# A change to a kernel

A Trainium2 kernel in raw Bass. Each change is traced through the code before it is run; then its result is given, and at the end why.

## The kernel

This version passes the check below. Parts that the changes do not touch are left out, as marked.

~~~python
import concourse.bass as bass
from concourse import mybir
from contextlib import ExitStack
def mixed_block_kernel(nc, x, ids, ctx_t, wqkv_t, wo_t, wr_t, wexp, ln1, ln2, decay, decay_row, bonus, w1_t, w2_t, out):
    F = mybir.dt.float32
    R = mybir.dt.float32r
    BF = mybir.dt.bfloat16
    I32 = mybir.dt.int32
    U32 = mybir.dt.uint32
    ALU = mybir.AluOpType
    ACT = mybir.ActivationFunctionType
    AX = mybir.AxisListType.X
    P = 128
    D = 256
    KC = D // P
    N = x.shape[0]
    NT = N // P
    B = 4
    S = N // B
    TB = S // P
    NE_A = ctx_t.shape[1]
    H = 16
    HD = D // H
    NE = wexp.shape[0]
    INTER = 512
    IC = INTER // P
    WE = wexp.shape[2]
# ... lines 28 to 31 left out
    EPS = 1e-5
    MAGIC = 12582912.0
    BIG = 1e30
    ctx = ExitStack()
    with ctx:
        base = ctx.enter_context(ExitStack())
        def sb(scope, name, shape, dt=F):
            return scope.enter_context(nc.sbuf_tensor(name, shape, dt))
# ... lines 40 to 46 left out
        wo = sb(base, "wo", [P, KC, D])
        wr = sb(base, "wr", [P, KC, NE])
        w1q = sb(base, "w1q", [P, KC, F1], BF)
        w2q = sb(base, "w2q", [P, FC, D], BF)
        ident = sb(base, "ident", [P, P])
        ident_b = sb(base, "ident_b", [P, P], BF)
        earlier = sb(base, "earlier", [P, P], BF)
# ... lines 54 to 73 left out
        neghalf = sb(base, "neghalf", [P, 1])
        stat6 = sb(base, "stat6", [P, 2, 6])
        mv = sb(base, "mv", [P, 5, NT, 2])
        rs = sb(base, "rs", [P, 5, NT])
        rs_tmp = sb(base, "rs_tmp", [P, 5, NT, 3])
        rs_qkv = sb(base, "rs_qkv", [P, NT])
        logit = sb(base, "logit", [P, NT, NE])
# ... lines 81 to 103 left out
        incl_i = sb(base, "incl_i", [P, NE], I32)
        slot_tok = sb(base, "slot_tok", [P, NSE], I32)
        wabs = sb(base, "wabs", [P, 2])
        wmean = sb(base, "wmean", [P, 2])
        wscale = sb(base, "wscale", [P, 2])
# ... lines 109 to 116 stand in the diff
        w2_raw = we_hi[:, WE + KC * F1:WE + KC * F1 + FC * D].bitcast(F)
        scope_a = ExitStack()
        ctx_hi = sb(scope_a, "ctx_hi", [P, KC, NE_A * D], R)
        ctx_lo = sb(scope_a, "ctx_lo", [P, KC, NE_A * D], R)
        a_h = sb(scope_a, "a_h", [P, 2, D])
        a_hi = sb(scope_a, "a_hi", [P, 2, KC, P], R)
        a_lo = sb(scope_a, "a_lo", [P, 2, KC, P], R)
        a_u = sb(scope_a, "a_u", [P, 2, D])
        a_sig = sb(scope_a, "a_sig", [P, 2, D])
        a_act = sb(scope_a, "a_act", [P, 2, D])
        a_acthi = sb(scope_a, "a_acthi", [P, 2, KC, P], R)
# ... lines 128 to 147 stand in the diff
        scope_q.close()
        scope_e = ExitStack()
        o_t = sb(scope_e, "o_t", [P, H // 4, S])
        h_tok = sb(scope_e, "h_tok", [P, 2, D])
        ho_t = sb(scope_e, "ho_t", [P, 2, KC, P])
        x2_n = sb(scope_e, "x2_n", [P, 2, D])
        x2_t = sb(scope_e, "x2_t", [P, 2, KC, P])
        scope_e.close()
        scope_b.close()
# ... lines 157 to 191 left out
        bank = [ctx.enter_context(nc.psum_tensor(f"bank{i}", [P, 512], F)) for i in range(8)]
        qk_dram = nc.dram_tensor("qk_dram", (B, 2, 2, D, S), F, kind="Internal").ap()
        xn_dram = nc.dram_tensor("xn_dram", (N, D), F, kind="Internal").ap()
# ... lines 195 to 200 left out
        in_expert = [sem(f"in_expert{i}") for i in range(RING)]
        split_done = sem("split_done")
# ... lines 203 to 206 left out
        stats_in = [sem(f"stats_in{i}") for i in range(5)]
        rstd_in = [sem(f"rstd_in{i}") for i in range(5)]
# ... lines 209 to 239 left out
        pack_in = [sem(f"pack_in{b}") for b in range(B)]
        pack_ones = sem("pack_ones")
        b_v = sem("b_v")
        b_vaug = sem("b_vaug")
        s_done = sem("s_done")
        max_done = sem("max_done")
        nm_tr = sem("nm_tr")
        nm_row = sem("nm_row")
        nm_in = [sem(f"nm_in{b}") for b in range(B)]
        st_done = sem("st_done")
        exp_done = sem("exp_done")
        mask_done = sem("mask_done")
        av_done = sem("av_done")
        o_copied = sem("o_copied")
        ep_ot = sem("ep_ot")
        ep_h = sem("ep_h")
        ep_ht = sem("ep_ht")
        ep_htc = sem("ep_htc")
        ep_wo = sem("ep_wo")
        ep_xn = sem("ep_xn")
        ep_xt = sem("ep_xt")
        ep_xtc = sem("ep_xtc")
        ep_lg = sem("ep_lg")
        ep_lgc = sem("ep_lgc")
        x12_in = sem("x12_in")
        xn_out = [sem(f"xn_out{i}") for i in range(2)]
# ... lines 266 to 307 left out
        d_gr = sem("d_gr")
        d_gtr = sem("d_gtr")
        d_gtc = sem("d_gtc")
        d_down = sem("d_down")
# ... lines 312 to 338 stand in the diff
        def values_of(b):
            return ctx_sb[:, :, b * S:(b + 1) * S]
        def keys_of(b):
            return bank[KEY_BANK[b]][:, :].rearrange("p (k t) -> p k t", k=KC)
        @block.sync
        def _(sp):
            xv = x.rearrange("(i p) d -> p i d", p=P)
            sp.dma_start(x_sb[:, 0:2, :], xv[:, 0:2, :]).then_inc(in_x[0], 16)
            sp.dma_start(ctx_sb[:, :, :], ctx_t.rearrange("(k p) e f -> p k (e f)", p=P)).then_inc(in_ctx, 16)
            sp.dma_start(ids_sb[:, :], ids).then_inc(in_small, 16)
            sp.dma_start(x_sb[:, 2:NT, :], xv[:, 2:NT, :]).then_inc(in_x[1], 16)
            for dst, src in ((ln1_sb, ln1), (ln2_row, ln2.to_broadcast([P, D])), (decay_sb, decay), (w_row, decay_row), (bonus_sb, bonus)):
                sp.dma_start(dst[:, :], src).then_inc(in_small, 16)
            sp.dma_start(wqkv[:, :, :], wqkv_t.rearrange("(k p) n -> p k n", p=P)).then_inc(in_attn_w, 16)
            sp.dma_start(wo[:, :, :], wo_t.rearrange("(k p) n -> p k n", p=P)).then_inc(in_attn_w, 16)
            sp.dma_start(wr[:, :, :], wr_t.rearrange("(k p) n -> p k n", p=P)).then_inc(in_attn_w, 16)
            sp.dma_start(w1_raw.rearrange("p (k n) -> p k n", k=KC), w1_t.rearrange("k p n -> p k n")).then_inc(in_ffn_w, 16)
            sp.dma_start(w2_raw.rearrange("p (k n) -> p k n", k=FC), w2_t.rearrange("k p n -> p k n")).then_inc(in_ffn_w, 16)
# ... lines 357 to 368 stand in the diff
                    for odd in range(2):
# ... lines 370 to 376 stand in the diff
                    sp.dma_start(qk_dram[b, qk].rearrange("l (k p) n -> p l k n", p=P),
                                 qk_parts[:, qk, :, :, :].bitcast(F)).then_inc(parts_out[b], 16)
            def store_max(b):
# ... lines 380 to 400 stand in the diff
                sp.wait_ge(m_y, done + 1)
                load_expert(e)
            for i in range(NT):
                sp.wait_ge(d_out, i + 1)
                sp.dma_start(out[i * P:(i + 1) * P, :], x_out[:, i % 2, :]).then_inc(out_done[i % 2], 16)
            for u in range(2):
                sp.wait_ge(out_done[u], 16 * (NT // 2))
        @block.gpsimd
        def _(pool):
            g = nc.gpsimd
            chain = [0]
            def link(ins):
                chain[0] += 1
                ins.then_inc(pool_chain, 1)
                pool.wait_ge(pool_chain, chain[0])
            def rsqrt(kind, i):
                pool.wait_ge(stats_in[kind], i + 1)
# ... lines 418 to 421 left out
            g.affine_select(out=ident[:, :], in_=ident[:, :], compare_op=ALU.not_equal, fill=1.0,
                            base=0, pattern=[[-1, P]], channel_multiplier=1).then_inc(consts, 1)
            for i in range(2):
                rsqrt(0, i).then_inc(rstd_in[0], 1)
# ... lines 426 to 432 left out
            for i in range(2, NT):
                rsqrt(0, i).then_inc(rstd_in[0], 1)
# ... lines 435 to 452 left out
            link(g.affine_select(out=causal[:, P:2 * P], in_=causal[:, P:2 * P], compare_op=ALU.is_ge,
                                 fill=-BIG, base=0, pattern=[[-1, P]], channel_multiplier=1))
            pool.sem_inc(consts, 1)
            g.memset(k_pack[0][:, :, :].bitcast(F), 1.0).then_inc(pack_ones, 1)
# ... lines 457 to 461 left out
            for i in range(NT):
                pool.wait_ge(a_y_in, i + 1)
                link(g.tensor_tensor(x_sb[:, i, :], x_sb[:, i, :], a_y[:, i % 2, 0, :], ALU.add))
                g.tensor_tensor(x_sb[:, i, :], x_sb[:, i, :], a_y[:, i % 2, 1, :], ALU.add).then_inc(a_x, 1)
                link(rsqrt(1, i))
                link(g.tensor_tensor(rs_tmp[:, 1, i, 1:2], rs[:, 1, i:i + 1], rs[:, 1, i:i + 1], ALU.mult))
                link(g.tensor_tensor(rs_tmp[:, 1, i, 1:2], rs_tmp[:, 1, i, 1:2], mv[:, 1, i, 1:2], ALU.mult))
                link(g.tensor_scalar(rs_tmp[:, 1, i, 1:2], rs_tmp[:, 1, i, 1:2], EPS, 1.0, ALU.add, ALU.mult))
                link(g.tensor_tensor(rs_tmp[:, 1, i, 2:3], rs_tmp[:, 1, i, 1:2], neghalf[:, :], ALU.pow))
                g.tensor_tensor(rs_qkv[:, i:i + 1], rs[:, 1, i:i + 1], rs_tmp[:, 1, i, 2:3], ALU.mult)\
# ... lines 472 to 478 stand in the diff
                r = e % RING
                hi = we_hi[:, r * WE:(r + 1) * WE]
                lo = we_lo[:, r * WE:(r + 1) * WE]
# ... lines 482 to 507 stand in the diff
            for s in range(NSLOT):
                if s >= 2:
                    pool.wait_ge(xg_in[s % 2], 16 * (s // 2))
                g.indirect_dma_start(xg[:, s, :], None, xn_dram,
                                     bass.IndirectOffsetOnAxis(slot_tok[:, s:s + 1], 0)).then_inc(xg_in[s % 2], 16)
            for e in range(RING, NE):
                split_expert(e)
            pool.wait_ge(stats_in[2], NT)
            for i in range(NT):
                g.tensor_tensor(x_sb[:, i, :], x_sb[:, i, :], res[:, i, :], ALU.add).then_inc(x12_in, 1)
# ... lines 518 to 520 left out
            def gather(i):
                if i >= YB:
                    pool.wait_ge(stats_in[3], i - YB + 1)
# ... lines 524 to 527 left out
            def c_times_v(b):
# ... lines 529 to 531 left out
                if b >= 2:
                    pool.wait_ge(c_ytr, TB * (b - 1))
                g.tensor_tensor(e_v[:, b % 2, :, :], e, values_of(b), ALU.mult).then_inc(c_ev, 1)
            def d_round(step):
                if step < NT:
                    pool.wait_ge(d_inv, step + 1)
                    g.tensor_scalar(q_h[:, step % 2, :], q_h[:, step % 2, :], q_inv[:, step, 0:1], MAGIC,
                                    ALU.mult, ALU.add).then_inc(d_hr, 1)
# ... lines 540 to 568 left out
        def _(act):
# ... lines 570 to 584 left out
            def a_shares2(i):
# ... lines 586 to 588 left out
                for e in range(2):
                    last = a.activation(a_y[:, i % 2, e, :], bank[2][:, e * D:(e + 1) * D], ACT.Copy,
                                        scale=emask[:, e, i:i + 1])
                last.then_inc(a_y01, 1)
            def b_turned(i):
                act.wait_ge(b_tr, i + 1)
                a.activation(h_t[:, :, i * P:(i + 1) * P], bank[6][:, 0:D].rearrange("p (k n) -> p k n", k=KC),
                             ACT.Copy).then_inc(b_ht, 1)
            def b_high(m):
# ... lines 598 to 601 left out
                a.activation(qk_parts[:, qk, 0, :, :], bank[7][:, :].rearrange("p (k n) -> p k n", k=KC),
                             ACT.Copy, scale=(HD ** -0.5 if qk == 0 else 1.0)).then_inc(b_hi, 1)
# ... lines 604 to 607 left out
            for i in range(NT + 4):
# ... lines 609 to 613 left out
                if i < NT:
# ... lines 615 to 617 left out
                    a.activation(a_acthi[:, i % 2, :, :].rearrange("p k n -> p (k n)"), bank[5][:, 0:D],
                                 ACT.Copy).then_inc(a_hi2_in, 1)
# ... lines 620 to 622 left out
                    a_first(i + 2)
                if i < NT:
                    a_shares2(i)
                if 2 <= i < NT + 2:
                    b_turned(i - 2)
# ... lines 628 to 674 stand in the diff
                act.wait_ge(m_tr, s + 1)
                if not first:
                    act.wait_ge(m_u, s - 1)
                a.activation(xg_hi[:, u, :, :].rearrange("p k n -> p (k n)"), bank[0][:, 0:D],
                             ACT.Copy).then_inc(m_xhi, 1)
# ... lines 680 to 682 left out
            def m_ahigh(s, u):
                act.wait_ge(m_at, s + 1)
                a.activation(act_hi[:, u, :, :].rearrange("p k n -> p (k n)"), bank[5][:, :],
                             ACT.Copy).then_inc(m_ahi, 1)
            def m_result(s, u, first=False):
# ... lines 688 to 690 left out
                a.activation(y_sb[:, u, :], bank[6 + u][:, 0:D], ACT.Copy).then_inc(m_yc, 1)
# ... lines 692 to 755 left out
            def d_gelu_of(i):
# ... lines 757 to 759 left out
                for c in range(2):
                    act.wait_ge(d_up, 2 * i + c + 1)
                    a.activation(q_g[:, i % 3, c * 512:(c + 1) * 512], bank[2 + c][:, :], ACT.Gelu,
                                 scale=q_deq[:, i, 0:1]).then_inc(d_gelu, 1)
# ... lines 764 to 778 left out
        def _(dve):
            v = nc.vector
            chain = [0]
            def link(ins):
                chain[0] += 1
                ins.then_inc(dve_chain, 1)
                dve.wait_ge(dve_chain, chain[0])
# ... lines 786 to 858 left out
            def b_norm(i):
                dve.wait_ge(rstd_in[1], i + 1)
# ... lines 861 to 864 left out
            def b_low(m):
                qk = m % 2
                dve.wait_ge(b_hi, m + 1)
                v.scalar_tensor_tensor(qk_parts[:, qk, 1, :, :], bank[7][:, :].rearrange("p (k n) -> p k n", k=KC),
                                       HD ** -0.5 if qk == 0 else 1.0, qk_parts[:, qk, 0, :, :].bitcast(F),
                                       ALU.mult, ALU.subtract).then_inc(b_lo, 1)
            def quantise(step):
                j = step // 3
                raw, dst = ((w1_raw, w1q), (w2_raw, w2q))[j]
                if step % 3 == 0:
                    link(v.tensor_scalar(raw, raw, wscale[:, j:j + 1], MAGIC, ALU.mult, ALU.add))
                elif step % 3 == 1:
                    link(v.tensor_scalar(raw, raw, MAGIC + 1.0, MAGIC - 1.0, ALU.min, ALU.max))
                else:
                    last = v.tensor_scalar(dst[:, :, :].rearrange("p k n -> p (k n)"), raw, MAGIC, None, ALU.subtract)
                    if j == 1:
                        last.then_inc(w_quant, 1)
            def row_max(m):
                b, h = where(m)
# ... lines 884 to 893 stand in the diff
            a_low(0)
            a_low(1)
            for i in range(2, 4):
                stats(0, i, x_sb[:, i, :])
# ... lines 898 to 900 left out
            for i in range(NT + 4):
# ... lines 902 to 923 left out
                if i == 1:
                    dve.wait_ge(in_ffn_w, 32)
                    v.tensor_reduce(wabs[:, 0:1], w1_raw, AX, ALU.add, apply_absolute_value=True)
                    v.tensor_reduce(wabs[:, 1:2], w2_raw, AX, ALU.add, apply_absolute_value=True).then_inc(w_abs_in, 1)
# ... lines 928 to 931 left out
            def ep_norm(i):
                t = i % TB
                dve.wait_ge(ep_ot, i + 1)
                o = ep_banks(i)[0][:, :].rearrange("p (h c) -> p h c", h=H)
                link(v.reciprocal(rden[:, t, :], o[:, :, HD]))
                if i >= 2:
                    dve.wait_ge(ep_ht, i - 1)
                v.tensor_tensor(h_tok[:, t, :].rearrange("p (h d) -> p h d", h=H), o[:, :, 0:HD],
                                rden[:, t, :].unsqueeze(2).to_broadcast([P, H, HD]), ALU.mult).then_inc(ep_h, 1)
            def ep_add(i):
                dve.wait_ge(ep_wo, i + 1)
                link(v.tensor_tensor(res[:, i, :], ep_banks(i)[1][:, D:2 * D], res[:, i, :], ALU.add))
                link(v.bn_stats(stat6[:, i % 2, :], res[:, i, :]))
                v.bn_aggr(mv[:, 2, i, :], stat6[:, i % 2, :]).then_inc(stats_in[2], 1)
            def ep_rms(i):
                dve.wait_ge(rstd_in[2], i + 1)
                if i >= 2:
                    dve.wait_ge(ep_xt, i - 1)
                    dve.wait_ge(xn_out[i % 2], 16 * (i // 2))
                v.scalar_tensor_tensor(x2_n[:, i % 2, :], res[:, i, :], rs[:, 2, i:i + 1], ln2_row[:, :],
# ... lines 952 to 988 stand in the diff
                last = v.tensor_copy(sel_f[:, c, :], top8i[:, :, c])
            link(last)
            for c in range(2):
                last = v.tensor_tensor(onehot[:, c, :, :], iota_e[:, :, :],
                                       sel_f[:, c, :].unsqueeze(2).to_broadcast([P, NT, NE]), ALU.is_equal)
            link(last)
            v.tensor_tensor(picked[:, 0:NT, :], onehot[:, 0, :, :], onehot[:, 1, :, :], ALU.add).then_inc(picked_in, 1)
# ... lines 996 to 1016 left out
            for c in range(2):
# ... lines 1018 to 1021 left out
                v.tensor_tensor(slot_val[:, c, :, :], slot_eq[:, c, :, :],
                                tok_no[:, :].unsqueeze(2).to_broadcast([P, NT, NSE]), ALU.mult).then_inc(route_oh, 1)
# ... lines 1024 to 1100 left out
            def c_result(i):
                dve.wait_ge(c_guess, i + 1)
                r, low = c_rec[:, i % 2, :], c_low[:, i % 2, :]
# ... lines 1104 to 1161 left out
        def _(pe):
            t_ = nc.tensor
# ... lines 1164 to 1167 left out
            def transpose_d(dst, src, chunks=KC, idt=None):
                for k in range(chunks):
                    last = t_.transpose(dst[:, k * P:(k + 1) * P], src[:, k * P:(k + 1) * P],
                                        ident[:, :] if idt is None else idt)
                return last
# ... lines 1173 to 1207 left out
            def b_product(n):
# ... lines 1209 to 1214 left out
                pe.wait_ge(b_ht, TB * (b + 1))
                for m in range(KC):
                    for k in range(KC):
                        last = t_.matmul(bank[7][:, m * S:(m + 1) * S],
                                         wqkv[:, k, qk * D + m * P:qk * D + (m + 1) * P],
                                         h_t[:, k, b * S:(b + 1) * S], start=(k == 0), stop=(k == KC - 1))
                last.then_inc(b_qk, 1)
            def score_rows(m):
                b, h = where(m)
                if h == 0:
                    pe.wait_ge(pack_in[b], 192)
# ... lines 1226 to 1233 stand in the diff
                last.then_inc(s_done, 1)
            a_first(0)
            a_first(1)
            for c in range(2):
                a_upper(0, c)
            for i in range(NT + 4):
# ... lines 1240 to 1253 left out
                if i == 2:
                    pe.wait_ge(w_abs_in, 1)
                    pe.wait_ge(consts, 2)
                    t_.matmul(bank[7][:, 0:2], ones_f[:, :], wabs[:, :], start=True, stop=True).then_inc(w_tot, 1)
# ... lines 1258 to 1264 left out
                for m in heads[2:]:
                    score_rows(m)
            def v_proj(b):
                for t in range(TB):
                    for k in range(KC):
                        last = t_.matmul(bank[1][:, t * D:(t + 1) * D], h_t[:, k, b * S + t * P:b * S + (t + 1) * P],
                                         wqkv[:, k, 2 * D:3 * D], start=(k == 0), stop=(k == KC - 1))
                last.then_inc(b_v, 1)
# ... lines 1273 to 1363 stand in the diff
            for i in range(NT):
                reps = NT - i
                last = t_.matmul(bank[1][:, (i + 1) * NE:(NT + 1) * NE].rearrange("p (i e) -> p i e", i=reps),
                                 ones_b[:, :], picked[:, i:i + 1, :].to_broadcast([P, reps, NE]),
# ... lines 1368 to 1444 left out
            def c_keys(i):
                b, tt = i // TB, i % TB
                dst = keys_of(b)
# ... lines 1448 to 1454 left out
            def c_result(i):
# ... lines 1456 to 1462 left out
                for j, (st, now) in enumerate(((q_st, e_now), (p_st, e_v))):
                    for k in range(KC):
                        dst = bank[i % 2][:, (1 - j) * D + k * P:(1 - j) * D + (k + 1) * P]
# ... lines 1466 to 1519 left out
def kernel(**inputs):
# ... lines 1521 to 1525 left out
    P, D = 128, 256
    x = arr("x")
    wg, wu, wd = arr("L0_ffn_Wg"), arr("L0_ffn_Wu"), arr("L0_ffn_Wd")
    NE, INTER = wg.shape[0], wg.shape[1]
# ... lines 1530 to 1560 left out
~~~

## The check

Each version is built for the chip and then run in the instruction-level simulator with its race detector on. The run must end, and the outputs must be finite and agree with the reference within bounds. A version can fail by a data race, a semaphore race, a deadlock, NaN or inf, wrong values, a read of memory that it has not written, or a refusal by the build. The simulator fills memory that was never written with NaN and refuses most reads of bytes that still belong to an earlier tile.

## Change 1, to the kernel above

~~~diff
--- before.py
+++ after.py
@@ -109,8 +109,14 @@
         YB = 4
         yc = sb(base, "yc", [P, YB, 2, D])
         hc = sb(base, "hc", [P, 2, D])
+        RING = 3
+        scope_p = ExitStack()
+        ring_hi = sb(scope_p, "ring_hi", [P, (RING - 1) * WE])
+        q_pack2 = sb(scope_p, "q_pack2", [P, H // 2, S], R)
+        ring_lo = sb(scope_p, "ring_lo", [P, RING * WE - H // 2 * S])
+        k_pack2 = sb(scope_p, "k_pack2", [P, H // 2, S], R)
+        scope_p.close()
         scope_w = ExitStack()
-        RING = 3
         we_hi = sb(scope_w, "we_hi", [P, RING * WE], R)
         we_lo = sb(scope_w, "we_lo", [P, RING * WE], R)
         w1_raw = we_hi[:, WE:WE + KC * F1].bitcast(F)
@@ -128,20 +134,23 @@
         a_actlo = sb(scope_a, "a_actlo", [P, 2, KC, P], R)
         a_y = sb(scope_a, "a_y", [P, 2, 2, D])
         scope_a.close()
-        CLEAR = 832
+        CLEAR = 832 - 4 * 3 * P
+        E_RING = 8
         scope_b = ExitStack()
         q_pack1 = sb(scope_b, "q_pack1", [P, H // 2, S], R)
         k_pack1 = sb(scope_b, "k_pack1", [P, H // 2, S], R)
-        E_sb = sb(scope_b, "E_sb", [P, 4, 3 * P])
+        E_sb = sb(scope_b, "E_sb", [P, E_RING, 3 * P])
         v_aug = sb(scope_b, "v_aug", [P, 2, TB, H, 2 * HD])
         junk = sb(scope_b, "junk", [P, 2, 3 * P], BF)
         negmax = sb(scope_b, "negmax", [P, 2, TB, H])
         negmax_t = sb(scope_b, "negmax_t", [H, S], R)
         rden = sb(scope_b, "rden", [P, 2, H])
-        clear = sb(scope_b, "clear", [P, CLEAR])
+        if CLEAR > 0:
+            clear = sb(scope_b, "clear", [P, CLEAR])
         q_pack0 = sb(scope_b, "q_pack0", [P, H // 2, S], R)
         k_pack0 = sb(scope_b, "k_pack0", [P, H // 2, S], R)
-        q_pack, k_pack = (q_pack0, q_pack1), (k_pack0, k_pack1)
+        q_pack = (q_pack0, q_pack1, q_pack2, q_pack0)
+        k_pack = (k_pack0, k_pack1, k_pack2, k_pack0)
         scope_q = ExitStack()
         qk_parts = sb(scope_q, "qk_parts", [P, 2, 2, KC, S], R)
         xn_b = sb(scope_q, "xn_b", [P, 2, D])
@@ -312,27 +321,38 @@
         d_out = sem("d_out")
         out_done = [sem(f"out_done{i}") for i in range(2)]
         block = ctx.enter_context(nc.Block())
-        NSTEP = B * H
-        S_FIRST, S_END = 3, 13
-        NM_STEP = 14
-        V_STEP = 11
+        NP = B * H // 2
+        HP = H // 2
+        ROWS = [[8, 9], [10], [11, 12], [13], [14, 15], [16], [17, 18], [19], [20, 21], [22], [23], [],
+                [24, 25], [26], [27, 28], [29], [30, 31]] + [[]] * (NP + HP - 17)
+        NM_AT = {5: 1, 11: 2, 17: 3}
         FIRST_HEADS = [0] * NT + [3, 6, 9, 12, H]
         W_PIECES = 4
-        AV_LAG = 3
-        EP_OT = [3, 5]
-        EP_HT = [6, 8]
-        EP_WO = [7, 9]
-        EP_XT = [11, 14]
-        EP_LG = [13, 15]
+        V_AT = 1
+        QUANT_AT = 2 * HP
+        SPLIT_AT = [2 * HP, 3 * HP]
+        EP_OT = [1, 2]
+        EP_HT = [2, 3]
+        EP_WO = [3, 4]
+        EP_RMS = [4, 5]
+        EP_XT = [5, 6]
+        EP_LG = [6, 7]
         def ep_banks(i):
             return (bank[2], bank[3]) if i == NT - 1 else (bank[0], bank[1])
-        def next_heads(h):
-            upto = [min(max(g - S_FIRST, 0) * H // (S_END - S_FIRST), H) for g in (h, h + 1)]
-            return range(*upto)
+        def x2_bank(i):
+            return ep_banks(i)[i % 2]
+        def row_banks(b):
+            return bank[0:2] if b == 0 else bank[2:4]
         def first_heads(i):
             return range(FIRST_HEADS[i], FIRST_HEADS[i + 1])
         def where(n):
             return n // H, n % H
+        def ep_tiles(m, at):
+            b, hp = m // HP, m % HP
+            return [(b - 1) * TB + t for t in range(TB) if b >= 1 and hp == at[t]]
+        def quad_at(m):
+            g = m // 2 - 1
+            return g if m % 2 == 0 and 0 <= g < NP // 2 else None
         KEY_BANK = [4, 5, 7, 3]
         EXP_BANK = [6, 2, 6, 2]
         G_LAG = 2
@@ -357,12 +377,12 @@
             def load_expert(e):
                 r = e % RING
                 sp.dma_start(we_lo[:, r * WE:(r + 1) * WE].bitcast(F), wexp[e]).then_inc(in_expert[r], 16)
-            for e in range(RING):
+            for e in range(RING - 1):
                 load_expert(e)
             def load_pack(b):
                 sp.wait_ge(parts_out[b], 32)
-                if b >= 2:
-                    sp.wait_ge(st_done, H * (b - 1))
+                if b == 3:
+                    sp.wait_ge(st_done, H)
                 else:
                     sp.wait_ge(pack_ones, b + 1)
                 for qk, pack, order in ((0, q_pack, (0, 1, 0)), (1, k_pack, (0, 0, 1))):
@@ -370,7 +390,7 @@
                         for c, part in enumerate(order):
                             r0 = 64 * odd + HD * c
                             src = qk_dram[b, qk, part].rearrange("(j o d) n -> o d j n", o=2, d=HD)[odd]
-                            sp.dma_start(pack[b % 2][r0:r0 + HD, :, :].bitcast(F), src).then_inc(pack_in[b], 16)
+                            sp.dma_start(pack[b][r0:r0 + HD, :, :].bitcast(F), src).then_inc(pack_in[b], 16)
             def store_parts(b):
                 for qk in range(2):
                     sp.wait_ge(b_lo, 2 * b + qk + 1)
@@ -380,21 +400,29 @@
                 sp.wait_ge(nm_row, b + 1)
                 for odd in range(2):
                     r0 = 64 * odd + 3 * HD
-                    sp.dma_start(q_pack[b % 2][r0:r0 + 1, :, :].bitcast(F), negmax_t[odd:H:2, :].bitcast(F)).then_inc(nm_in[b], 16)
+                    sp.dma_start(q_pack[b][r0:r0 + 1, :, :].bitcast(F), negmax_t[odd:H:2, :].bitcast(F)).then_inc(nm_in[b], 16)
+            def store_x2(i):
+                sp.wait_ge(ep_xn, i + 1)
+                sp.dma_start(xn_dram[i * P:(i + 1) * P, :], x2_n[:, i % 2, :]).then_inc(xn_out[i % 2], 16)
             store_parts(0)
             load_pack(0)
             for b in range(1, B):
                 store_parts(b)
             load_pack(1)
-            for b in range(B + 1):
-                if b < B:
-                    store_max(b)
-                if 1 <= b < B - 1:
-                    load_pack(b + 1)
-                for i in range((b - 1) * TB, b * TB):
-                    if i >= 0:
-                        sp.wait_ge(ep_xn, i + 1)
-                        sp.dma_start(xn_dram[i * P:(i + 1) * P, :], x2_n[:, i % 2, :]).then_inc(xn_out[i % 2], 16)
+            load_pack(2)
+            store_max(0)
+            store_max(1)
+            load_pack(3)
+            store_max(2)
+            for i in range(TB):
+                store_x2(i)
+            store_max(3)
+            for i in range(TB, 2 * TB):
+                store_x2(i)
+            sp.wait_ge(st_done, 3 * H)
+            load_expert(RING - 1)
+            for i in range(2 * TB, NT):
+                store_x2(i)
             sp.wait_ge(route_pos, 1)
             for e in range(RING, NE):
                 done = sp.value_load(incl_i[0:1, e - RING:e - RING + 1], min_val=0, max_val=NSLOT)
@@ -472,7 +500,8 @@
                     .then_inc(rstd_in[1], 1)
             pool.wait_ge(a_down, 2 * NT)
             pool.wait_ge(stats_in[1], NT)
-            g.memset(k_pack[1][:, :, :].bitcast(F), 1.0).then_inc(pack_ones, 1)
+            for i in range(1, 3):
+                g.memset(k_pack[i][:, :, :].bitcast(F), 1.0).then_inc(pack_ones, 1)
             for i in range(2):
                 g.memset(v_aug[:, i, :, :, :], 1.0).then_inc(pack_ones, 1)
             def split_expert(e):
@@ -482,26 +511,25 @@
                 pool.wait_ge(in_expert[r], 16 * (e // RING + 1))
                 link(g.tensor_scalar(hi, lo.bitcast(F), 1.0, 0.0, ALU.mult, ALU.add))
                 g.tensor_tensor(lo, lo.bitcast(F), hi.bitcast(F), ALU.subtract).then_inc(split_done, 1)
-            for n in range(NSTEP + H):
-                b, h = where(n)
-                if n < NSTEP:
-                    pool.wait_ge(exp_done, n + 1)
-                    diag = E_sb[:, n % 4, :]
-                    g.affine_select(out=diag[:, 0:P], in_=diag[:, 0:P], compare_op=ALU.is_ge, fill=0.0,
-                                    base=0, pattern=[[1, P]], channel_multiplier=-1)
-                    g.affine_select(out=diag[:, 2 * P:3 * P], in_=diag[:, 2 * P:3 * P], compare_op=ALU.is_ge,
-                                    fill=0.0, base=0, pattern=[[1, P]], channel_multiplier=-1)\
-                        .then_inc(mask_done, 1)
-                if b >= 1:
-                    for t in range(TB):
-                        if h == EP_WO[t] + 1:
-                            i = (b - 1) * TB + t
-                            pool.wait_ge(stats_in[2], i + 1)
-                            link(g.tensor_tensor(rs_tmp[:, 2, i, 1:2], mv[:, 2, i, 0:1], mv[:, 2, i, 0:1], ALU.mult))
-                            link(g.tensor_tensor(rs_tmp[:, 2, i, 1:2], rs_tmp[:, 2, i, 1:2], mv[:, 2, i, 1:2], ALU.add))
-                            link(g.tensor_scalar(rs_tmp[:, 2, i, 1:2], rs_tmp[:, 2, i, 1:2], EPS, 1.0, ALU.add, ALU.mult))
-                            g.tensor_tensor(rs[:, 2, i:i + 1], rs_tmp[:, 2, i, 1:2], neghalf[:, :], ALU.pow)\
-                                .then_inc(rstd_in[2], 1)
+            for m in range(NP + HP):
+                if m < NP:
+                    for n in (2 * m, 2 * m + 1):
+                        pool.wait_ge(exp_done, n + 1)
+                        diag = E_sb[:, n % E_RING, :]
+                        g.affine_select(out=diag[:, 0:P], in_=diag[:, 0:P], compare_op=ALU.is_ge, fill=0.0,
+                                        base=0, pattern=[[1, P]], channel_multiplier=-1)
+                        g.affine_select(out=diag[:, 2 * P:3 * P], in_=diag[:, 2 * P:3 * P], compare_op=ALU.is_ge,
+                                        fill=0.0, base=0, pattern=[[1, P]], channel_multiplier=-1)\
+                            .then_inc(mask_done, 1)
+                for i in ep_tiles(m, EP_WO):
+                    pool.wait_ge(stats_in[2], i + 1)
+                    link(g.tensor_tensor(rs_tmp[:, 2, i, 1:2], mv[:, 2, i, 0:1], mv[:, 2, i, 0:1], ALU.mult))
+                    link(g.tensor_tensor(rs_tmp[:, 2, i, 1:2], rs_tmp[:, 2, i, 1:2], mv[:, 2, i, 1:2], ALU.add))
+                    link(g.tensor_scalar(rs_tmp[:, 2, i, 1:2], rs_tmp[:, 2, i, 1:2], EPS, 1.0, ALU.add, ALU.mult))
+                    g.tensor_tensor(rs[:, 2, i:i + 1], rs_tmp[:, 2, i, 1:2], neghalf[:, :], ALU.pow)\
+                        .then_inc(rstd_in[2], 1)
+            pool.wait_ge(st_done, B * H)
+            split_expert(RING - 1)
             pool.wait_ge(route_tok, 1)
             for u in range(2):
                 pool.wait_ge(xn_out[u], 16 * (NT // 2))
@@ -628,47 +656,43 @@
             def v_copy(b):
                 act.wait_ge(b_v, b + 1)
                 if b < 2:
-                    act.wait_ge(pack_ones, 4)
+                    act.wait_ge(pack_ones, 5)
                 a.activation(v_aug[:, b % 2, :, :, 0:HD],
                              bank[1][:, :].rearrange("p (t h d) -> p t h d", t=TB, h=H), ACT.Copy).then_inc(b_vaug, 1)
             def nm_copy(b):
                 act.wait_ge(nm_tr, b + 1)
                 if b >= 1:
                     act.wait_ge(nm_in[b - 1], 32)
-                a.activation(negmax_t[:, :], bank[1][0:H, 0:S], ACT.Copy, scale=-1.0).then_inc(nm_row, 1)
+                a.activation(negmax_t[:, :], row_banks(b)[0][0:H, 0:S], ACT.Copy, scale=-1.0).then_inc(nm_row, 1)
             v_copy(0)
             nm_copy(0)
             act.wait_ge(parts_out[B - 1], 32)
-            for n in range(NSTEP + H):
-                b, h = where(n)
-                if n < NSTEP:
-                    act.wait_ge(st_done, n + 1)
-                    if n >= 4:
-                        act.wait_ge(av_done, n - 3)
-                    a.activation(E_sb[:, n % 4, :], bank[4 + n % 2][:, 0:3 * P], ACT.Exp).then_inc(exp_done, 1)
-                m = n - AV_LAG
-                if 0 <= m < NSTEP and m % 4 == 3:
-                    gidx = m // 4
-                    act.wait_ge(av_done, m + 1)
+            for m in range(NP + HP):
+                b, hp = m // HP, m % HP
+                if m < NP:
+                    for n in (2 * m, 2 * m + 1):
+                        act.wait_ge(st_done, n + 1)
+                        if n >= E_RING:
+                            act.wait_ge(av_done, n - E_RING + 1)
+                        a.activation(E_sb[:, n % E_RING, :], bank[4 + n % 2][:, 0:3 * P], ACT.Exp).then_inc(exp_done, 1)
+                if m in NM_AT:
+                    nm_copy(NM_AT[m])
+                gidx = quad_at(m)
+                if gidx is not None:
+                    act.wait_ge(av_done, 4 * (gidx + 1))
                     if gidx >= 4:
                         act.wait_ge(ep_ot, TB * (gidx // 4))
                     a.activation(o_t[:, gidx % 4, :], bank[6 + gidx % 2][:, 0:S], ACT.Copy).then_inc(o_copied, 1)
-                if n < NSTEP and b + 1 < B:
-                    if h == V_STEP:
-                        v_copy(b + 1)
-                    if h == NM_STEP:
-                        nm_copy(b + 1)
-                if b >= 1:
-                    for t in range(TB):
-                        i = (b - 1) * TB + t
-                        if h == EP_HT[t]:
-                            act.wait_ge(ep_ht, i + 1)
-                            a.activation(ho_t[:, t, :, :], ep_banks(i)[1][:, 0:D].rearrange("p (k n) -> p k n", k=KC),
-                                         ACT.Copy).then_inc(ep_htc, 1)
-                        if h == EP_XT[t]:
-                            act.wait_ge(ep_xt, i + 1)
-                            a.activation(x2_t[:, t, :, :], ep_banks(i)[0][:, 0:D].rearrange("p (k n) -> p k n", k=KC),
-                                         ACT.Copy).then_inc(ep_xtc, 1)
+                if hp == V_AT and b + 1 < B:
+                    v_copy(b + 1)
+                for i in ep_tiles(m, EP_HT):
+                    act.wait_ge(ep_ht, i + 1)
+                    a.activation(ho_t[:, i % TB, :, :], ep_banks(i)[1][:, 0:D].rearrange("p (k n) -> p k n", k=KC),
+                                 ACT.Copy).then_inc(ep_htc, 1)
+                for i in ep_tiles(m, EP_XT):
+                    act.wait_ge(ep_xt, i + 1)
+                    a.activation(x2_t[:, i % TB, :, :], x2_bank(i)[:, 0:D].rearrange("p (k n) -> p k n", k=KC),
+                                 ACT.Copy).then_inc(ep_xtc, 1)
             act.wait_ge(gate_d, 1)
             a.activation(gate[:, 1, :], gate[:, 0, :], ACT.Exp).then_inc(gate_e, 1)
             def m_xhigh(s, u, first=False):
@@ -884,10 +908,12 @@
                 dve.wait_ge(s_done, m + 1)
                 if h == 0 and b >= 2:
                     dve.wait_ge(nm_tr, b - 1)
+                if h == 0 and b >= 1:
+                    dve.wait_ge(nm_row, b)
                 for t in range(TB):
                     keys = (t + 1) * P
                     last = v.tensor_tensor_reduce(
-                        out=junk[:, m % 2, t * P:t * P + keys], in0=bank[(2 if b >= 1 else 0) + h % 2][:, t * P:t * P + keys],
+                        out=junk[:, m % 2, t * P:t * P + keys], in0=row_banks(b)[h % 2][:, t * P:t * P + keys],
                         in1=causal[:, 2 * P - keys:2 * P], scale=1.0, scalar=-3e38, op0=ALU.add, op1=ALU.max,
                         accum_out=negmax[:, b % 2, t, h:h + 1])
                 last.then_inc(max_done, 1)
@@ -952,37 +978,35 @@
                                        ALU.mult, ALU.mult).then_inc(ep_xn, 1)
             def ep_top(i):
                 dve.wait_ge(ep_lg, i + 1)
-                link(v.tensor_copy(logit[:, i, :], ep_banks(i)[0][:, D:D + NE]))
+                link(v.tensor_copy(logit[:, i, :], x2_bank(i)[:, D:D + NE]))
                 link(v.max(top8[:, i, :], logit[:, i, :]))
                 v.max_index(top8i[:, i, :], top8[:, i, :], logit[:, i, :]).then_inc(ep_lgc, 1)
-            for n in range(NSTEP + H):
-                b, h = where(n)
-                if n < 6:
-                    quantise(n)
-                if 1 <= b <= RING and h < W_PIECES:
-                    e = b - 1
-                    if h == 0:
-                        dve.wait_ge(in_expert[e], 16)
-                    piece = slice(e * WE + h * WE // W_PIECES, e * WE + (h + 1) * WE // W_PIECES)
-                    link(v.tensor_copy(we_hi[:, piece], we_lo[:, piece].bitcast(F)))
-                    low = v.tensor_tensor(we_lo[:, piece], we_lo[:, piece].bitcast(F), we_hi[:, piece].bitcast(F),
-                                          ALU.subtract)
-                    if h == W_PIECES - 1:
-                        low.then_inc(split_done, 1)
-                if b >= 1:
-                    for t in range(TB):
-                        i = (b - 1) * TB + t
-                        if h == EP_OT[t]:
-                            ep_norm(i)
-                        if h == EP_WO[t]:
-                            ep_add(i)
-                        if h == EP_WO[t] + 3:
-                            ep_rms(i)
-                        if h == EP_LG[t]:
-                            ep_top(i)
-                if n < NSTEP and b + 1 < B:
-                    for j in next_heads(h):
-                        row_max((b + 1) * H + j)
+            def split_piece(e, j):
+                if j == 0:
+                    dve.wait_ge(in_expert[e], 16)
+                piece = slice(e * WE + j * WE // W_PIECES, e * WE + (j + 1) * WE // W_PIECES)
+                link(v.tensor_copy(we_hi[:, piece], we_lo[:, piece].bitcast(F)))
+                low = v.tensor_tensor(we_lo[:, piece], we_lo[:, piece].bitcast(F), we_hi[:, piece].bitcast(F),
+                                      ALU.subtract)
+                if j == W_PIECES - 1:
+                    low.then_inc(split_done, 1)
+            for m in range(NP + HP):
+                for r in ROWS[m]:
+                    for n in (2 * r, 2 * r + 1):
+                        row_max(n)
+                for i in ep_tiles(m, EP_OT):
+                    ep_norm(i)
+                for i in ep_tiles(m, EP_WO):
+                    ep_add(i)
+                for i in ep_tiles(m, EP_RMS):
+                    ep_rms(i)
+                for i in ep_tiles(m, EP_LG):
+                    ep_top(i)
+                if 0 <= m - QUANT_AT < 6:
+                    quantise(m - QUANT_AT)
+                for e, at in enumerate(SPLIT_AT):
+                    if 0 <= m - at < W_PIECES:
+                        split_piece(e, m - at)
             dve.wait_ge(ep_lgc, NT)
             v.tensor_tensor(gate[:, 0, :], top8[:, :, 1], top8[:, :, 0], ALU.subtract).then_inc(gate_d, 1)
             for c in range(2):
@@ -1226,8 +1250,8 @@
                 if m >= 2:
                     pe.wait_ge(max_done, m - 1)
                 r = slice(64 * (h % 2), 64 * (h % 2) + 3 * HD)
-                q, k = q_pack[b % 2], k_pack[b % 2]
-                dst = bank[(2 if b >= 1 else 0) + h % 2]
+                q, k = q_pack[b], k_pack[b]
+                dst = row_banks(b)[h % 2]
                 for t in range(TB):
                     last = t_.matmul(dst[:, t * P:t * P + (t + 1) * P], q[r, h // 2, t * P:(t + 1) * P],
                                      k[r, h // 2, 0:(t + 1) * P], start=True, stop=True)
@@ -1273,91 +1297,115 @@
             def max_rows(b):
                 pe.wait_ge(max_done, H * (b + 1))
                 for t in range(TB):
-                    last = t_.transpose(bank[1][0:H, t * P:(t + 1) * P], negmax[:, b % 2, t, :], ident[:, :])
+                    last = t_.transpose(row_banks(b)[0][0:H, t * P:(t + 1) * P], negmax[:, b % 2, t, :], ident[:, :])
                 last.then_inc(nm_tr, 1)
-            def score_cols(n):
-                b, h = where(n)
-                if h == 0:
+            def heads_of(r):
+                b, j = r // HP, r % HP
+                return b, j, [slice(64 * odd, 64 * odd + 3 * HD) for odd in range(2)]
+            def score_row_pair(r):
+                b, j, parts = heads_of(r)
+                if j == 0:
+                    pe.wait_ge(pack_in[b], 192)
+                    pe.wait_ge(nm_row, b)
+                pe.wait_ge(max_done, 2 * r)
+                q, k = q_pack[b], k_pack[b]
+                for t in range(TB):
+                    for odd in range(2):
+                        last = t_.matmul(bank[2 + odd][:, t * P:t * P + (t + 1) * P],
+                                         q[parts[odd], j, t * P:(t + 1) * P], k[parts[odd], j, 0:(t + 1) * P],
+                                         start=True, stop=True)
+                        if t == TB - 1:
+                            last.then_inc(s_done, 1)
+            def score_col_pair(r):
+                b, j, _ = heads_of(r)
+                if j == 0:
                     pe.wait_ge(nm_in[b], 32)
-                if n >= 2:
-                    pe.wait_ge(exp_done, n - 1)
-                r = slice(64 * (h % 2), 64 * (h % 2) + 3 * HD + 1)
-                q, k = q_pack[b % 2], k_pack[b % 2]
-                dst = bank[4 + n % 2]
-                t_.matmul(dst[:, 0:S], k[r, h // 2, 0:P], q[r, h // 2, :], start=True, stop=True)
-                t_.matmul(dst[:, S:S + P], k[r, h // 2, P:S], q[r, h // 2, P:S], start=True, stop=True)\
-                    .then_inc(st_done, 1)
-            def weighted_values(n):
-                b, h = where(n)
-                pe.wait_ge(mask_done, n + 1)
-                if h == 0:
+                if r >= 1:
+                    pe.wait_ge(exp_done, 2 * r)
+                q, k = q_pack[b], k_pack[b]
+                parts = [slice(64 * odd, 64 * odd + 3 * HD + 1) for odd in range(2)]
+                for odd in range(2):
+                    t_.matmul(bank[4 + odd][:, 0:S], k[parts[odd], j, 0:P], q[parts[odd], j, :], start=True, stop=True)
+                for odd in range(2):
+                    t_.matmul(bank[4 + odd][:, S:S + P], k[parts[odd], j, P:S], q[parts[odd], j, P:S],
+                              start=True, stop=True).then_inc(st_done, 1)
+            def weighted_values(g):
+                b = 4 * g // H
+                pe.wait_ge(mask_done, 4 * g + 4)
+                if g % 4 == 0:
                     pe.wait_ge(b_vaug, b + 1)
-                if n % 4 == 0 and n >= 8:
-                    pe.wait_ge(o_copied, n // 4 - 1)
-                r = slice(32 * (h % 4), 32 * (h % 4) + 32)
-                E = E_sb[:, n % 4, :]
-                dst = bank[6 + n // 4 % 2]
-                t_.matmul(dst[r, 0:S], v_aug[:, b % 2, 0, h, :], E[:, 0:S], start=True, stop=False)
-                t_.matmul(dst[r, P:S], v_aug[:, b % 2, 1, h, :], E[:, S:S + P], start=False, stop=True)\
-                    .then_inc(av_done, 1)
+                if g >= 2:
+                    pe.wait_ge(o_copied, g - 1)
+                dst = bank[6 + g % 2]
+                for half in range(TB):
+                    for n in range(4 * g, 4 * g + 4):
+                        h = n % H
+                        r = slice(32 * (n % 4), 32 * (n % 4) + 32)
+                        E = E_sb[:, n % E_RING, :]
+                        if half == 0:
+                            t_.matmul(dst[r, 0:S], v_aug[:, b % 2, 0, h, :], E[:, 0:S], start=True, stop=False)
+                        else:
+                            t_.matmul(dst[r, P:S], v_aug[:, b % 2, 1, h, :], E[:, S:S + P], start=False, stop=True)\
+                                .then_inc(av_done, 1)
             pe.wait_ge(b_lo, 2 * B)
             pe.wait_ge(max_done, H)
             v_proj(0)
+            max_rows(0)
             pe.wait_ge(b_vaug, 1)
-            max_rows(0)
-            for n in range(NSTEP + H):
-                b, h = where(n)
-                if n < NSTEP:
-                    score_cols(n)
-                if 0 <= n - AV_LAG < NSTEP:
-                    weighted_values(n - AV_LAG)
-                if b >= 1:
-                    for t in range(TB):
-                        i = (b - 1) * TB + t
-                        if h == EP_OT[t]:
-                            pe.wait_ge(o_copied, 4 * b)
-                            if 1 <= i < NT - 1:
-                                pe.wait_ge(ep_h, i)
-                            if 2 <= i < NT - 1:
-                                pe.wait_ge(ep_lgc, i if t == 0 else i - 1)
-                            for gr in range(H // 4):
-                                last = t_.transpose(ep_banks(i)[0][:, gr * P:(gr + 1) * P], o_t[:, gr, t * P:(t + 1) * P],
-                                                    ident[:, :])
-                            last.then_inc(ep_ot, 1)
-                        if h == EP_HT[t]:
-                            pe.wait_ge(ep_h, i + 1)
-                            if 1 <= i < NT - 1:
-                                pe.wait_ge(stats_in[2], i)
-                            pe.wait_ge(b_vaug, min(b + 1, B))
-                            pe.wait_ge(nm_row, min(b + 1, B))
-                            transpose_d(ep_banks(i)[1], h_tok[:, t, :]).then_inc(ep_ht, 1)
-                        if h == EP_WO[t]:
-                            pe.wait_ge(ep_htc, i + 1)
-                            for k in range(KC):
-                                last = t_.matmul(ep_banks(i)[1][:, D:2 * D], ho_t[:, t, k, :], wo[:, k, :],
-                                                 start=(k == 0), stop=(k == KC - 1))
-                            last.then_inc(ep_wo, 1)
-                        if h == EP_XT[t]:
-                            pe.wait_ge(ep_xn, i + 1)
-                            pe.wait_ge(ep_h, b * TB)
-                            if 1 <= i < NT - 1:
-                                pe.wait_ge(ep_lgc, i)
-                            transpose_d(ep_banks(i)[0], x2_n[:, i % 2, :]).then_inc(ep_xt, 1)
-                        if h == EP_LG[t]:
-                            pe.wait_ge(ep_xtc, i + 1)
-                            for k in range(KC):
-                                last = t_.matmul(ep_banks(i)[0][:, D:D + NE], x2_t[:, t, k, :], wr[:, k, :],
-                                                 start=(k == 0), stop=(k == KC - 1))
-                            last.then_inc(ep_lg, 1)
-                if n < NSTEP and b + 1 < B:
-                    for j in next_heads(h):
-                        score_rows((b + 1) * H + j)
-                    if h == V_STEP:
-                        pe.wait_ge(stats_in[2], TB * b)
-                        v_proj(b + 1)
-                    if h == NM_STEP:
-                        pe.wait_ge(b_vaug, b + 2)
-                        max_rows(b + 1)
+            for m in range(NP + HP):
+                b, hp = m // HP, m % HP
+                if m < NP:
+                    score_col_pair(m)
+                if m in NM_AT:
+                    max_rows(NM_AT[m])
+                for r in ROWS[m]:
+                    score_row_pair(r)
+                gidx = quad_at(m)
+                if gidx is not None:
+                    weighted_values(gidx)
+                if hp == V_AT and b + 1 < B:
+                    if b >= 1:
+                        pe.wait_ge(av_done, H * b)
+                        pe.wait_ge(ep_lgc, TB * (b - 1))
+                    v_proj(b + 1)
+                for i in ep_tiles(m, EP_OT):
+                    t = i % TB
+                    pe.wait_ge(o_copied, 4 * b)
+                    if 1 <= i < NT - 1:
+                        pe.wait_ge(ep_h, i)
+                    if 2 <= i < NT - 1:
+                        pe.wait_ge(ep_lgc, i if t == 0 else i - 1)
+                    for gr in range(H // 4):
+                        last = t_.transpose(ep_banks(i)[0][:, gr * P:(gr + 1) * P], o_t[:, gr, t * P:(t + 1) * P],
+                                            ident[:, :])
+                    last.then_inc(ep_ot, 1)
+                for i in ep_tiles(m, EP_WO):
+                    t = i % TB
+                    pe.wait_ge(ep_htc, i + 1)
+                    for k in range(KC):
+                        last = t_.matmul(ep_banks(i)[1][:, D:2 * D], ho_t[:, t, k, :], wo[:, k, :],
+                                         start=(k == 0), stop=(k == KC - 1))
+                    last.then_inc(ep_wo, 1)
+                for i in ep_tiles(m, EP_HT):
+                    t = i % TB
+                    pe.wait_ge(ep_h, i + 1)
+                    if 1 <= i < NT - 1:
+                        pe.wait_ge(stats_in[2], i)
+                    pe.wait_ge(b_vaug, min(b + 1, B))
+                    transpose_d(ep_banks(i)[1], h_tok[:, t, :]).then_inc(ep_ht, 1)
+                for i in ep_tiles(m, EP_LG):
+                    t = i % TB
+                    pe.wait_ge(ep_xtc, i + 1)
+                    for k in range(KC):
+                        last = t_.matmul(x2_bank(i)[:, D:D + NE], x2_t[:, t, k, :], wr[:, k, :],
+                                         start=(k == 0), stop=(k == KC - 1))
+                    last.then_inc(ep_lg, 1)
+                for i in ep_tiles(m, EP_XT):
+                    t = i % TB
+                    pe.wait_ge(ep_xn, i + 1)
+                    pe.wait_ge(ep_h, b * TB)
+                    pe.wait_ge(stats_in[2], i + 1)
+                    transpose_d(x2_bank(i), x2_n[:, i % 2, :]).then_inc(ep_xt, 1)
             pe.wait_ge(picked_in, 1)
             flat = picked[:, :, :].rearrange("p i e -> p (i e)")
             t_.matmul(bank[1][:, 0:(NT + 1) * NE], earlier[:, :], flat, start=True, stop=False)
~~~

### Trace

1. Hunks in order.
   - Allocation: RING moves up. `scope_p` lays ring_hi, q_pack2, ring_lo and k_pack2, then closes, so we_hi and we_lo reuse the bytes. E_sb grows from 4 to 8 slots, `clear` becomes conditional, and the packs become 4-tuples.
   - Constants: pair steps m = 0..39 (NP=32, HP=8), ROWS, NM_AT, V_AT=1, new EP_* steps, x2_bank, row_banks.
   - SP: two experts loaded early, load_pack(2) early, a new store order, expert 2 after `st_done` 48.
   - Pool: ones for two packs, masks per pair, split of expert 2 at the end.
   - ACT: exp per pair, nm_copy from row_banks, v_copy at hp=1.
   - DVE: extra nm_row wait, quantise at m=16..21, split pieces at m=16 and 24.
   - PE: paired rows and columns, quads of values, v_proj at hp=1, the epilogue reordered as OT, WO, HT, LG, XT.

2. Sizes. CLEAR = 832 - 1536 < 0, so `clear` is absent. E_sb grows by 1536 words while 832 go, so scope_b grows by 704 words, 2816 bytes per partition. The full SBUF total cannot be formed from the printed lines.

3. Where are the new packs? ring_hi is 2·WE words, so q_pack2 starts at slot 2 of we_hi. ring_lo ends at 5·WE, so k_pack2 starts at slot 2 of we_lo. Each is 8·256 = 2048 words. With gate, up and down at INTER=512 and D=256, WE should be 2048+1024 = 3072; the packing line is left out. If so, both packs fit slot 2.

4. Does anything else live in slot 2 of we_hi? `w2_raw = we_hi[:, WE + KC * F1:WE + KC * F1 + FC * D]`. The gelu writes two 512-column pieces, so F1=1024 and FC=8. Then w2_raw spans words 5120..7168 and q_pack2 spans 6144..8192. The shared 1024 words are pairs j=0..3. `load_pack(2)` lands there long before `quantise` step 3 at m=19, so half of w2_raw would be ternarised from q values. Before the change quantise ran at n<6 and nothing else used those words. This would be a fault if WE=3072: the simulator refuses most reads of bytes that still belong to an earlier tile.

5. Is that overlap also a race? At m=19 DVE runs ep_add(2) before quantise. It waits `ep_wo` 3, which PE raises at m=19 after score_col_pair(19), the last reader of j=3. Matmuls complete in program order according to the Trainium skill's TensorE page, so the bytes are ordered there and only the contents are lost.

6. Deadlock in the row schedule? PE m=0 runs rows 8 and 9 with nm_row 1, given by nm_copy(0) before the ACT loop. Row 16 at m=5 needs nm_row 2. PE's max_rows(1) comes just before it, with max_done 32 from rows 8..15 (m=0..4), and ACT's nm_copy(1) at m=5 needs only exps 10 and 11. Row 24 at m=12 needs pack 3; SP issues it after store_max(1), with `st_done` 16 reached at m=7. Columns at m=24 need nm_in[3], with max_rows(3) at m=17 and two store_x2 ahead of it fed by EP_RMS at m=12 and 13. No cycle appears.

7. E ring reuse: exp n=8 at ACT m=4 waits av_done 1, and PE's quad 0 ran at m=2. Slot n%8 is therefore free. Closed by `act.wait_ge(av_done, n - E_RING + 1)`.

8. v_aug reuse: v_copy(2) rewrites v_aug[0]. PE waits av_done 16 before v_proj(2), and v_copy(2) follows b_v 3. That side holds.

9. Bank 1 is shared by v_proj and the epilogue. In block b=1, PE at m=9 (hp=1) runs v_proj(2), filling bank[1][:, 0:512]. ACT at m=9 then runs v_copy(2), reading `bank[1][:, :]` and raising b_vaug to 3 (v_copy(0) gave 1, v_copy(1) at m=1 gave 2).

10. At m=10 (hp=2) PE runs HT for tile 0: `transpose_d(ep_banks(i)[1], h_tok[:, t, :])`, writing bank[1][:, 0:256]. Its bank wait is `pe.wait_ge(b_vaug, min(b + 1, B))` = 2, already met since m=1. Formerly V_STEP=11 came after HT at h=6 and 8, so b+1 covered the latest copy; with V_AT=1 ahead of EP_HT=2 the latest copy is number 3.

11. Does another wait at PE m=9..10 imply v_copy(2) is done?
   - score_col_pair(10) waits exp_done 20. Exps 18 and 19 precede v_copy(2) in ACT's m=9.
   - score_row_pair(23) waits max_done 46, from DVE. DVE's ACT waits there are nm_row 2 at most, raised at m=5.
   - weighted_values(4) waits mask_done 20 (after exp 19), b_vaug 2 and o_copied 3.
   - OT(0) and OT(1) wait o_copied 4, raised at ACT m=8, and OT(1) also ep_h 1.
   - HT(0) waits ep_h 1, which DVE raises after ep_ot 1, itself from PE.

   None passes through v_copy(2). ACT's next increment that could carry it is exp 20, awaited by no PE line before HT(0).

12. So ACT's read and PE's write meet in the same bytes of bank 1 with no order. The skill's PSUM page names a TensorE write beside a ScalarE access to one bank and quadrant as a collision, and says values go wrong. The same gap recurs in block 2: HT at m=18 waits b_vaug 3 while v_copy(3) raises 4.

13. Remaining places. SP loads expert 2 over k_pack2 after st_done 48, past its last column reads. Pool splits slot 2 after st_done 64. x2_bank and max_rows operands stay on legal engines.

14. Ranking. The bank 1 race at m=10 follows from printed lines alone and comes before any output comparison. The w2_raw overlap rests on WE and would show later. The forecast is a data race between v_copy(2) and the HT transpose of tile 0.

Verdict before the run: it fails with a data race (chance of passing: 4 in 100).

### Result

The version failed with a data race.

~~~text
PsumBankConflict: PSUM bank conflict (core 0): PE WRITE(bank1) and the earlier Activation READ(bank1) both use PSUM bank 1, partitions 0-31, and nothing orders them: the earlier instruction is Activation instruction #95 and engine PE is only synchronized with Activation instructions through #94.
Prior Instruction I-1256 : ACT Activation wait:S[b_v]>=3 out=[dt.float32@v_aug_set:[[2048, 128], [32, 32], [1, 16]]] in=[dt.float32@bank1_set:[[512, 128], [1, 512]], 0, 1, 0] func=ActivationFunctionType.Copy  update:S[b_vaug]++1
Current Instruction I-3591 :  PE Matmult wait:S[b_vaug]>=2 out=[dt.float32@bank1_set:[[512, 128], [1, 128]]] in=[dt.float32@ident_set:[[128, 128], [1, 128]], dt.float32@h_tok_set:[[512, 128], [1, 128]]] start_tensor_calc=True stop_tensor_calc=True is_transpose=True tile_size=(128, 128) tile_position=(0, 0) 
~~~

## Trying a fix

Steps 9 to 12 found this: Activation #95 is v_copy(2), raising `b_vaug` to 3; PE's HT(0) waits only 2. It must wait for copy b + 2. Step 4's likely `w2_raw` overlap is mended too: the raw weights move below slot 2, and the first split follows their use.

~~~diff
--- before.py
+++ after.py
@@ -120,6 +120,6 @@
         we_hi = sb(scope_w, "we_hi", [P, RING * WE], R)
         we_lo = sb(scope_w, "we_lo", [P, RING * WE], R)
-        w1_raw = we_hi[:, WE:WE + KC * F1].bitcast(F)
-        w2_raw = we_hi[:, WE + KC * F1:WE + KC * F1 + FC * D].bitcast(F)
+        w1_raw = we_hi[:, 2 * WE - FC * D - KC * F1:2 * WE - FC * D].bitcast(F)
+        w2_raw = we_hi[:, 2 * WE - FC * D:2 * WE].bitcast(F)
         scope_a = ExitStack()
         ctx_hi = sb(scope_a, "ctx_hi", [P, KC, NE_A * D], R)
@@ -331,5 +331,5 @@
         V_AT = 1
         QUANT_AT = 2 * HP
-        SPLIT_AT = [2 * HP, 3 * HP]
+        SPLIT_AT = [2 * HP + 1, 3 * HP]
         EP_OT = [1, 2]
         EP_HT = [2, 3]
@@ -1392,5 +1392,5 @@
                     if 1 <= i < NT - 1:
                         pe.wait_ge(stats_in[2], i)
-                    pe.wait_ge(b_vaug, min(b + 1, B))
+                    pe.wait_ge(b_vaug, min(b + 2, B))
                     transpose_d(ep_banks(i)[1], h_tok[:, t, :]).then_inc(ep_ht, 1)
                 for i in ep_tiles(m, EP_LG):
~~~

HT now waits for v_copy(2) or v_copy(3), which ACT issues one step earlier without needing HT, so no cycle arises. With WE likely 3072, the raw weights take words 2048..6144. Expert 0's third piece reaches word 2048 only at m=19, after w1's last read at m=18 and a linked step 3. No space is added. Unprinted uses of slot 0 and later phases remain the risk. Chance of passing: 82 in 100.

The patched version passed the check.

The run confirms the stronger `b_vaug` wait, which cures the fault; the patched version was not run on a chip. The three lines on `w1_raw`, `w2_raw` and `SPLIT_AT` rest on left-out sizes, as "likely" marks. No run tested them alone, so the overlap of step 4 is not proven. The try's "the first split follows their use" is too wide: expert 0's split starts at m=17, while `quantise` runs to m=21, and with those sizes only its third and fourth pieces, at m=19 and m=20, touch w1's words. Given up: HT starting before the next `v_copy` ends, and one step of expert 0's split.

## Why change 1 failed

The rule is in the Trainium skill's PSUM page: a TensorE write and a ScalarE read on one bank and quadrant need ordering. Before the change `V_STEP = 11` put the next copy after both HT steps, h=6 and 8, so a wait for b + 1 covered every copy issued by then. On a chip an overlap raises `PSUM_COLLISION` with wrong reads, and an early transpose overwrites the values.

The trace in hindsight. Steps 10 and 11 decided it, with the value 2 and the missing edge.

Step 6, "needs only exps 10 and 11", is false: `nm_copy(1)` also waits `nm_tr` 2 and `nm_in[0]` 32. Both can be met, so its conclusion stands. Step 4, "nothing else used those words", is false: with the sizes it assumes, the old split of expert 2 wrote the shared words in block 3, after quantise. Its "half of w2_raw" is too wide as well: `load_pack` and `store_max` write only partitions 0 to 48 and 64 to 112 of those columns, and the rest keep their weights.

Steps 3 and 4 inferred WE=3072, F1=1024 and FC=8, which no printed line sets. The second fault is likely, but no run showed it: the first run stopped at the bank conflict, and the patched version had already moved `w2_raw` to end at 2·WE, where `q_pack2` starts. The block 2 recurrence in step 12 was not shown by a run either; the same changed wait asks for 4 there.

To carry over. When a schedule change moves one engine's use of a PSUM bank and quadrant ahead of another engine's use of them, recompute each counted wait such as `b_vaug >= b + 1` against the uses now issued before it.
